# Tail of attention and routing of the last batch: final softmax division shared between GpSimd and VectorE, route limits on ScalarE, W1 splits and filler matmuls moved

A Trainium2 kernel in raw Bass, reviewed for correctness before it was run.

## The reference

~~~python
import numpy as np
import jax
import jax.numpy as jnp
def _softmax(x, axis=-1):
    return jax.nn.softmax(x, axis=axis)
def _gelu(x):
    return jax.nn.gelu(x, approximate=True)
def _silu(x):
    return jax.nn.silu(x)
def _sigmoid(x):
    return jax.nn.sigmoid(x)
def _layernorm(x, axis=-1, eps=1e-05):
    m = jnp.mean(x, axis=axis, keepdims=True)
    v = jnp.var(x, axis=axis, keepdims=True)
    return (x - m) / jnp.sqrt(v + eps)
def _scatter_add(tgt, idx, src, axis=0):
    return tgt.at[idx].add(src)
def _segment_sum(src, seg, n):
    return jax.ops.segment_sum(src, seg, n)
kernel_name = 'mk_adaln_d1_jaxref_r8_9622e4'
def setup_inputs(seed: int=0):
    np.random.seed(seed)
    _w = jnp.asarray
    def _L0_attn_setup():
        import jax, jax.numpy as jnp
        import numpy as np
        HEADS, HEAD_SIZE, FREQS, MAX_PERIOD = (16, 64, 32, 1250)
        D_MODEL = 128
        NEG_INF = -1000000000.0
        def sinusoid_embedding(seq_len, frequencies, max_period):
            pos = np.arange(seq_len, dtype=np.float64)[:, None]
            idx = np.arange(frequencies)[None, :]
            inv_freq = max_period ** (-(idx // 2 * 2) / frequencies)
            angle = pos * inv_freq
            table = np.where(idx % 2 == 0, np.sin(angle), np.cos(angle))
            return table.astype(np.float32)
        def relative_causal(scores):
            L = scores.shape[-1]
            d = jnp.clip(jnp.arange(L)[:, None] - jnp.arange(L)[None, :], 0, L - 1)
            return jnp.take_along_axis(scores, d[None, None, :, :], axis=-1)
        key = jax.random.key(seed)
        ks = jax.random.split(key, 4)
        u = np.sqrt(3.0)
        inp = jax.random.normal(ks[0], (2, 256, D_MODEL), dtype=jnp.float32)
        qkv = jax.random.uniform(ks[1], (D_MODEL, 3, HEADS, HEAD_SIZE), jnp.float32, -u, u)
        q_bias = jnp.zeros((HEADS, HEAD_SIZE), jnp.float32)
        positional = jax.random.uniform(ks[2], (FREQS, HEADS, HEAD_SIZE), jnp.float32, -u, u)
        out_kernel = jax.random.uniform(ks[3], (HEADS * HEAD_SIZE, D_MODEL), jnp.float32, -u, u)
        out_bias = jnp.zeros((D_MODEL,), jnp.float32)
        return {'input': inp, 'qkv': qkv, 'q_bias': q_bias, 'positional': positional, 'out_kernel': out_kernel, 'out_bias': out_bias}
    _L0_attn_in = _L0_attn_setup()
    def _L0_ffn_setup():
        import jax, jax.numpy as jnp
        import numpy as np
        B, S, D, H, E = (8, 256, 128, 512, 16)
        key = jax.random.key(seed)
        ks = jax.random.split(key, 4)
        sd = 1.0 / np.sqrt(D).astype(np.float32)
        sh = 1.0 / np.sqrt(H).astype(np.float32)
        return {'x': jax.random.normal(ks[0], (B, S, D), jnp.float32), 'Wg': jax.random.normal(ks[1], (D, E), jnp.float32) * sd, 'bg': jnp.zeros((E,), jnp.float32), 'W1': jax.random.normal(ks[2], (E, D, H), jnp.float32) * sd, 'b1': jnp.zeros((E, H), jnp.float32), 'W2': jax.random.normal(ks[3], (E, H, D), jnp.float32) * sh, 'b2': jnp.zeros((E, D), jnp.float32)}
    _L0_ffn_in = _L0_ffn_setup()
    _L0_c = _w((lambda *s: np.random.randn(*s).astype(np.float32) * 0.05)(8, 128))
    _L0_wmod = _w((lambda *s: np.random.randn(*s).astype(np.float32) * 0.05)(128, 6 * 128) * 128 ** (-0.5))
    _d = {'L0_attn_input': _L0_attn_in['input'], 'L0_attn_qkv': _L0_attn_in['qkv'], 'L0_attn_q_bias': _L0_attn_in['q_bias'], 'L0_attn_positional': _L0_attn_in['positional'], 'L0_attn_out_kernel': _L0_attn_in['out_kernel'], 'L0_attn_out_bias': _L0_attn_in['out_bias'], 'L0_ffn_Wg': _L0_ffn_in['Wg'], 'L0_ffn_bg': _L0_ffn_in['bg'], 'L0_ffn_W1': _L0_ffn_in['W1'], 'L0_ffn_b1': _L0_ffn_in['b1'], 'L0_ffn_W2': _L0_ffn_in['W2'], 'L0_ffn_b2': _L0_ffn_in['b2'], 'L0_c': _L0_c, 'L0_wmod': _L0_wmod}
    _x0 = _d['L0_attn_input']
    _d['L0_attn_input'] = jax.random.normal(jax.random.fold_in(jax.random.key(seed), 1), (8, 512, 128), dtype=_x0.dtype)
    del _x0
    return _d
def reference(L0_attn_input, L0_attn_qkv, L0_attn_q_bias, L0_attn_positional, L0_attn_out_kernel, L0_attn_out_bias, L0_ffn_Wg, L0_ffn_bg, L0_ffn_W1, L0_ffn_b1, L0_ffn_W2, L0_ffn_b2, L0_c, L0_wmod):
    def _L0_attn_ref(input, qkv, q_bias, positional, out_kernel, out_bias):
        import jax, jax.numpy as jnp
        import numpy as np
        HEADS, HEAD_SIZE, FREQS, MAX_PERIOD = (16, 64, 32, 1250)
        D_MODEL = 128
        NEG_INF = -1000000000.0
        def sinusoid_embedding(seq_len, frequencies, max_period):
            pos = np.arange(seq_len, dtype=np.float64)[:, None]
            idx = np.arange(frequencies)[None, :]
            inv_freq = max_period ** (-(idx // 2 * 2) / frequencies)
            angle = pos * inv_freq
            table = np.where(idx % 2 == 0, np.sin(angle), np.cos(angle))
            return table.astype(np.float32)
        def relative_causal(scores):
            L = scores.shape[-1]
            d = jnp.clip(jnp.arange(L)[:, None] - jnp.arange(L)[None, :], 0, L - 1)
            return jnp.take_along_axis(scores, d[None, None, :, :], axis=-1)
        b, s, x = input.shape
        n, h = (HEADS, HEAD_SIZE)
        w = qkv * (3.0 * x * h * n) ** (-0.25)
        q, k, v = jnp.einsum('bsx,xAnh->Abnsh', input, w)
        q = q + q_bias[:, None, :]
        a = jnp.einsum('bnqh,bnkh->bnqk', q, k) * h ** (-0.5)
        sins = jnp.asarray(np.sqrt(2.0) * sinusoid_embedding(s, FREQS, MAX_PERIOD))
        emb = jnp.einsum('sf,fnh->nsh', sins, positional * FREQS ** (-0.5))
        pos_scores = jnp.einsum('bnqh,nvh->bnqv', q, emb) * h ** (-0.5)
        a = a + relative_causal(pos_scores)
        mask = jnp.tril(jnp.ones((s, s), dtype=bool))
        a = jax.nn.softmax(jnp.where(mask, a, NEG_INF), axis=-1)
        o = jnp.einsum('bnqk,bnkh->bqnh', a, v).reshape(b, s, n * h)
        fan_in, fan_out = out_kernel.shape
        out = o @ (out_kernel * (fan_in * fan_out) ** (-0.25)) + out_bias
        return out
    def _L0_ffn_ref(x, Wg, bg, W1, b1, W2, b2):
        import jax, jax.numpy as jnp
        import numpy as np
        B, S, D, H, E = (8, 256, 128, 512, 16)
        d = x.shape[-1]
        xf = x.reshape(-1, d)
        n_tok = xf.shape[0]
        n_exp = Wg.shape[1]
        cap = -(-n_tok // n_exp)
        score = jax.nn.softmax(xf @ Wg + bg, axis=-1)
        gate = jnp.max(score, axis=-1)
        idx = jnp.argmax(score, axis=-1)
        onehot = jax.nn.one_hot(idx, n_exp, dtype=jnp.int32)
        pos = jnp.sum((jnp.cumsum(onehot, axis=0) - 1) * onehot, axis=-1)
        keep = pos < cap
        safe_pos = jnp.where(keep, pos, cap - 1)
        buf = jnp.zeros((n_exp, cap, d), x.dtype).at[idx, safe_pos].add(jnp.where(keep[:, None], xf, 0.0))
        h = jax.nn.relu(jnp.einsum('ecd,edh->ech', buf, W1) + b1[:, None, :])
        y = jnp.einsum('ech,ehd->ecd', h, W2) + b2[:, None, :]
        out = y[idx, safe_pos] * gate[:, None]
        out = jnp.where(keep[:, None], out, 0.0)
        return out.reshape(x.shape)
    x = L0_attn_input
    mod = (_silu(L0_c) @ L0_wmod).reshape(L0_c.shape[0], 6, 1, -1)
    sa, ca, ga, sb, cb, gb = (mod[:, 0], mod[:, 1], mod[:, 2], mod[:, 3], mod[:, 4], mod[:, 5])
    ga = (2 * (ga >= 0) - 1) * jnp.maximum(jnp.abs(ga), 0.25)
    gb = (2 * (gb >= 0) - 1) * jnp.maximum(jnp.abs(gb), 0.25)
    h = _layernorm(x, axis=-1) * (1 + ca) + sa
    x = x + ga * _L0_attn_ref(h, L0_attn_qkv, L0_attn_q_bias, L0_attn_positional, L0_attn_out_kernel, L0_attn_out_bias)
    h = _layernorm(x, axis=-1) * (1 + cb) + sb
    x = x + gb * _L0_ffn_ref(h, L0_ffn_Wg, L0_ffn_bg, L0_ffn_W1, L0_ffn_b1, L0_ffn_W2, L0_ffn_b2)
    return x
_drawn_inputs = setup_inputs
def setup_inputs(seed=0):
    import zlib
    import numpy as np
    out = dict(_drawn_inputs(seed))
    spreads = {'L0_attn_q_bias': (0.0, 0.8),
     'L0_attn_out_bias': (0.0, 0.32),
     'L0_ffn_bg': (0.0, 0.466),
     'L0_ffn_b1': (0.0, 0.8),
     'L0_ffn_b2': (0.0, 0.8)}
    factors = {'L0_attn_positional': 8.0}
    for name, (base, spread) in spreads.items():
        noise = np.random.default_rng([zlib.crc32(name.encode()), seed]).standard_normal(out[name].shape)
        drawn = base * np.exp(spread * noise) if base else spread * noise
        out[name] = jnp.asarray(drawn.astype(out[name].dtype))
    for name, factor in factors.items():
        out[name] = (out[name] * factor).astype(out[name].dtype)
    return out
~~~

## The kernel before

This version passed the check below.

Parts that the change does not touch are left out, as marked.

~~~python
from contextlib import ExitStack
import numpy as np
import concourse.bass as bass
from concourse import mybir
F32 = mybir.dt.float32
F32R = mybir.dt.float32r
BF16 = mybir.dt.bfloat16
U32 = mybir.dt.uint32
ALU = mybir.AluOpType
ACT = mybir.ActivationFunctionType
AX = mybir.AxisListType
P = 128
B, S, D = 8, 512, 128
HEADS, HD, FREQS = 16, 64, 32
PAIRS = HEADS // 2
NJ = B * PAIRS
TILES = B * S // P
QT = S // P
E, FF = 16, 512
CAP = B * S // E
NB = FF // P
ST = CAP // P
EPS = 1e-5
C_QKV = (3.0 * D * HD * HEADS) ** -0.25
C_OUT = (HEADS * HD * D) ** -0.25
NEG = -1e30
BIG = 3e38
WP = 2 * P + P
RW = 3 * D + 1
NOWHERE = 8 * B * S
GW = [S, 384, 384]
NSLOT = 5
EARLY = 3
LAGGING = 9
GROUPS = [[(q, 0) for q in range(4)], [(q, 1) for q in range(1, 4)], [(2, 2), (3, 2), (3, 3)]]
QOFF = [0, 128, 384, 768]
KOFF = [0, 512, 896, 1152]
PW = 1280
V_FIRST = [(0, 0), (0, 3), (0, 1), (0, 2)]
V_OF = [(0, 0, 3)] + [(0, 1, t) for t in range(4)] + [(1, 0, t) for t in range(3)]
WALL = 3 * P + 2 * FREQS
KLO = 1
TURN = [0, 1, 2, 3, 4, 5]
ORDER = [3, 2, 1, 0]
def program(nc, x_d, xt_d, wall_d, wv_d, cols_d, wo_d, bo_d, wg_d, bg_d, w1_d, w2_d, b2_d, wmod_d,
            consts_d, ktab_d, iota_d, out_d):
    ctx = ExitStack()
    with ctx:
        def sb(name, shape, dt=F32):
            return ctx.enter_context(nc.sbuf_tensor(name, shape, dt))
        def sem(name):
            return ctx.enter_context(nc.semaphore(name))
# ... lines 53 to 142 left out
        bank = [ctx.enter_context(nc.psum_tensor(f"bank{i}", [P, 512], F32)) for i in range(8)]
        scb, trb, prb, otb, opb = bank[0:2], bank[2:4], bank[4:6], bank[6], bank[7]
        free = [*trb, *prb, *scb]
        xtb = prb[1]
        half_o = [otb, scb[1]]
        V_INTO = [opb, prb[1], trb[0], trb[1]]
        xbuf = nc.dram_tensor("xbuf", [E * CAP, RW], F32).ap()
        mod_dram = nc.dram_tensor("mod_rows", [B, 3 * D], F32).ap()
        names = ("ident consts open small wall0 wall1 wall2 w_v ktab kxt wlq x0 x1 wmod wmodb misc b2 wo zero "
                 "e_silu silu wg_mm bias xtl xtb bga scr csum wgc fhi flo whi wlo wlo_k mod_mm modT mev mrow modb gates "
                 "st1 st2 rst1 rs1 xn t_x hn vhi vlo hld wv qh ql kl kt wos ol x2t t_a t_s nmr "
                 "sc tt ex rc nm tr evA evB pv oe qp qe kp ke vp ve op "
                 "dch pch va1 va2 x2 rst2 rs2 xh h2a h2 lt le lg lge lm lex oh gate gg pre prx idx scat filled x2st "
                 "xlh iota oneh h2h h2l tok xl0 xl1 xl2 xl3 xl4 thr w0 w1 w2 w3 w4 w5 w6 w7 w1h w1l tx xt xl hm hr ym y yi ysc0 ysc1 ysc2 ysc3").split()
        s = {n: sem("s_" + n) for n in names}
        class Chain:
            def __init__(self, eng, semaphore):
                self.eng, self.sem, self.n = eng, semaphore, 0
            def __call__(self, ins):
                self.n += 1
                ins.then_inc(self.sem, 1)
                self.eng.wait_ge(self.sem, self.n)
        def wait(eng, name, value):
            if value > 0:
                eng.wait_ge(s[name], value)
        def waits(eng, *pairs):
# ... lines 169 to 175 left out
        def q_raw(a0, a1, h):
            return (slice(None), slice(a0, a1), slice(h * HD, (h + 1) * HD))
        def g_of(tile, a0, a1):
            return tile[:, a0:a1, 0:2 * P].rearrange("p a (h c) -> p a h c", h=2)[:, :, :, HD:P]
        def g_mm(a0, a1):
            i = a0 // 4
            into = scb[1] if a0 == 0 else trb[i]
            return into[:, (a0 - 4 * i) * P:(a1 - 4 * i) * P].rearrange("p (a h w) -> p a h w", h=2, w=HD)
        def b_mm(a0):
            return (prb[1] if a0 == 0 else otb)[HD:P, 480:496].rearrange("p (h a) -> p h a", h=2)
        def one(tile, b, *rest):
            return tile[(slice(None), bass.ds(b, 1)) + rest]
        def down_bank(e, t):
            return bank[0] if e >= E - 2 and t == ST - 1 else bank[6 + e % 2]
        block = ctx.enter_context(nc.Block())
        @block.sync
        def _(sp):
            sp.dma_start(x[:, 0:2, :], x_d[:, 0:2, :]).then_inc(s["x0"], 16)
            sp.dma_start(smallT[:, :], cols_d).then_inc(s["small"], 16)
            sp.dma_start(ident, consts_d[:, 0:128]).then_inc(s["ident"], 16)
            sp.dma_start(h2T[HD:P, :], ktab_d).then_inc(s["ktab"], 16)
            sp.dma_start(consts[:, 512:], consts_d[:, 128:]).then_inc(s["consts"], 16)
            for h in range(2):
                sp.dma_start(kx[HD:P, h, :], ktab_d[:, 0:P]).then_inc(s["kxt"], 16)
            sp.dma_start(wall[:, 1:4, :], wall_d[:, 1:4, :]).then_inc(s["wall1"], 16)
# ... lines 201 to 214 left out
            def rows(e):
                sp.dma_start(slots[:, e % NSLOT, :, :], xbuf.rearrange("(e t p) w -> e p t w", p=P, t=ST)[e])\
                    .then_inc(s[f"xl{e % NSLOT}"], 16)
            def rows_of(e):
                return xbuf.rearrange("(e t p) w -> e p t w", p=P, t=ST)[e]
            def early_rows(e):
                sp.dma_start(slots[:, e, :, 0:D], rows_of(e)[:, :, 0:D]).then_inc(s["xlh"], 16)
            def other_columns(e):
                sp.dma_start(slots[:, e, :, D:RW], rows_of(e)[:, :, D:RW]).then_inc(s[f"xl{e}"], 16)
            def turn(b, first, last):
                if first:
# ... lines 226 to 282 left out
        def _(gp):
# ... lines 284 to 325 left out
            def modulate_last():
                for i in range(2):
                    there, n = row[:, 2 * i:2 * i + 2, 0:D], B + i
                    gp.wait_ge(s["xh"], n)
                    gp.tensor_tensor(there, xh[:, 2 * i:2 * i + 2, :], one(modb, B - 1, 1).to_broadcast([P, 2, D]),
                                     ALU.mult).then_inc(s["h2a"], 1)
                    gp.wait_ge(s["h2a"], n)
                    gp.tensor_tensor(there, there, one(modb, B - 1, 0).to_broadcast([P, 2, D]), ALU.add)\
                        .then_inc(s["h2"], 1)
            def gated(b):
                p = b - 1
                waits(gp, ("modb", 16), ("gate", b))
                gp.tensor_tensor(row[:, :, 2 * D:3 * D], rsm[:, 2, :, None].to_broadcast([P, QT, D]),
                                 one(modb, p, 2).to_broadcast([P, QT, D]), ALU.mult).then_inc(s["gg"], 1)
            def scatter(b, tiles):
                waits(gp, ("filled", 64), ("gg", b), ("h2", b), ("thr", b), ("idx", b), ("x2st", 16 * b))
                for t in tiles:
                    gp.indirect_dma_start(out=xbuf, out_offset=bass.IndirectOffsetOnAxis(ap=sidx[:, t:t + 1], axis=0),
                                          in_=row[:, t, :], in_offset=None,
                                          bounds_check=E * CAP - 1, oob_is_err=False).then_inc(s["scat"], 16)
            def low_q(j, h):
                waits(gp, ("pch", 1), ("qh", 2 * j + h + 1))
                gp.tensor_tensor(qlo[:, h, :], qx[:, h, P:S], qhi[:, h, :], ALU.subtract).then_inc(s["ql"], 1)
            def divide(j, par, h, *others):
                waits(gp, ("pch", 1), ("rc", 2 * j + h + 1), *others)
                for q in range(QT):
                    part = prob[:, par, h, QOFF[q]:QOFF[q] + P * (q + 1)]
                    end = gp.tensor_scalar(part, part, rsum[:, par, 4 * h + q:4 * h + q + 1], 1.0,
                                           ALU.mult, ALU.mult)
                end.then_inc(s["nm"], 1)
            def turn(b, first, last):
                for a in range(PAIRS):
# ... lines 358 to 376 left out
                            gated(b)
                        if a == 6:
                            scatter(b, (0, 1))
                        if a == 7:
                            scatter(b, (2, 3))
                    if not last and a == 4:
                        low(b + 1)
                    divide(j, a % 2, 0)
                    if not first and a == 2:
                        root(1, b)
                    if not (last and a == PAIRS - 1):
                        low_q(j + 1, 0)
                    divide(j, a % 2, 1, *([("scat", 64 * b)] if a == 7 and not first else []))
            low_wq(1, 4, 0, 1)
            low_wq(1, 4, 1, 2)
            low_q(0, 0)
            low_wk(1, 4, 3)
            low_wv()
            batches(turn)
            root(1, B, True)
            modulate_last()
            gp.wait_ge(s["h2"], B + 1)
            gp.wait_ge(s["xlh"], 16 * EARLY)
            scatter(B, range(QT))
            def expert(e, r):
                waits(gp, ("pch", 1), ("yi", e + 1))
                for t in range(ST):
                    gp.wait_ge(s["y"], ST * e + t + 1)
# ... lines 405 to 413 left out
        def _(act):
# ... lines 415 to 419 left out
            def high_g(a0, a1, after, name):
                act.wait_ge(s["wg_mm"], after)
                act.activation(g_of(whi, a0, a1), g_mm(a0, a1), ACT.Copy).then_inc(s[name], 1)
            def bias_g(a0, a1, after):
                act.wait_ge(s["wg_mm"], after)
                act.activation(qbias[HD:P, :, a0:a1],
                               b_mm(a0)[:, :, a0:a1], ACT.Copy, scale=1.0 / C_QKV).then_inc(s["bias"], 1)
            def high_wv():
                act.wait_ge(s["w_v"], 16)
                act.activation(wvhi[:, :], wv, ACT.Copy).then_inc(s["wv"], 1)
            def high_wo():
                act.wait_ge(s["wo"], 16)
                act.activation(wohi[:, :, :], wo, ACT.Copy).then_inc(s["wos"], 1)
            act.wait_ge(s["small"], 16)
            act.activation(silu[:, 0, :], smallT[:, 8:16], ACT.Exp, scale=-1.0).then_inc(s["e_silu"], 1)
            act.activation(qbias[0:HD, :, :], smallT[0:HD, 80:96].rearrange("p (h a) -> p h a", h=2), ACT.Copy,
                           scale=1.0 / C_QKV).then_inc(s["bias"], 1)
            act.wait_ge(s["wall0"], 16)
            act.activation(whi[:, 0, 0:2 * P].rearrange("p (h c) -> p h c", h=2)[:, :, 0:HD],
                           wall[:, 0, 0:P].rearrange("p (h d) -> p h d", h=2), ACT.Copy).then_inc(s["fhi"], 1)
            act.activation(whi[:, 0, 2 * P:3 * P], wall[:, 0, P:2 * P], ACT.Copy).then_inc(s["fhi"], 1)
            high_g(0, 1, 1, "fhi")
            bias_g(0, 1, 2)
# ... lines 443 to 457 left out
            def high_q(j, h):
                act.wait_ge(s["qe"], 2 * j + h + 1)
                act.activation(qhi[:, h, :], qx[:, h, P:S], ACT.Copy).then_inc(s["qh"], 1)
            def evac_v(n, source, g, t):
                act.wait_ge(s["vp"], n)
                act.activation(v[:, g, t, :], source[:, :], ACT.Copy).then_inc(s["ve"], 1)
            def first_step(k):
                if k == 2:
# ... lines 466 to 494 left out
            def evac_o(j):
                act.wait_ge(s["pv"], j + 1)
                act.activation(ohi[:, :], otb[:, :], ACT.Copy, scale=C_QKV * C_OUT).then_inc(s["oe"], 1)
            def token_rows(b):
                act.wait_ge(s["t_a"], b)
                wait(act, "scat", 64 * (b - 1))
                act.activation(row[:, :, D:2 * D], xtb[:, :].rearrange("p (t d) -> p t d", t=QT), ACT.Copy)\
                    .then_inc(s["x2"], 1)
            def xhat_last():
                act.wait_ge(s["x2"], B)
                act.wait_ge(s["nmr"], 1)
                for i in range(2):
                    for q in (2 * i, 2 * i + 1):
                        end = act.activation(xh[:, q, :], row[:, q, D:2 * D], ACT.Identity, bias=vare[:, 1, q:q + 1],
                                             scale=rstd[:, 1, q:q + 1])
                    end.then_inc(s["xh"], 1)
            def high_rows(i):
                act.wait_ge(s["h2"], B + i)
                act.activation(h2hi[:, 2 * i:2 * i + 2, :], row[:, 2 * i:2 * i + 2, 0:D], ACT.Copy)\
                    .then_inc(s["h2h"], 1)
            def gated_last():
                act.wait_ge(s["gate"], B)
                for t in range(QT):
                    end = act.activation(row[:, t, 2 * D:3 * D], modb[:, B - 1, 2, :], ACT.Copy,
                                         scale=rsm[:, 2, t:t + 1])
                end.then_inc(s["gg"], 1)
            def gates(b):
                act.wait_ge(s["lm"], b)
                act.activation(lgt[:, 2, :], lgt[:, 1, :], ACT.Exp).then_inc(s["lex"], 1)
            def turn(b, first, last):
                for a in range(PAIRS):
                    step(8 * b + a, a % 2, b, a, first, last)
            def step(j, par, b, a, first, last):
# ... lines 528 to 561 left out
            for h in range(2):
                act.activation(khi[HD:P, h, :], h2T[HD:P, :], ACT.Copy).then_inc(s["kt"], 1)
            def high_wq(a0, a1, h):
                act.activation(whi[q_cols(a0, a1, h)], wall[q_raw(a0, a1, h)], ACT.Copy).then_inc(s["whi"], 1)
            def high_wk(a0, a1):
                act.activation(whi[:, a0:a1, 2 * P:3 * P], wall[:, a0:a1, P:2 * P], ACT.Copy).then_inc(s["whi"], 1)
            act.wait_ge(s["modT"], 2)
            normed(0, opb)
# ... lines 570 to 575 left out
            high_q(0, 0)
            evac_k(0, 0)
            evac_k(0, 1)
            high_g(1, 4, 3, "whi")
            batches(turn)
            def high_w1(r, landed):
                act.wait_ge(s[f"w{r}"], landed)
                act.activation(w1hi[:, r % 2, :, :], w1[:, r, :, :], ACT.Copy).then_inc(s["w1h"], 1)
            for i in (1, 3, 5):
                evac_pt(NJ - 1, i, free[i])
            for i in range(2):
                half = slice(i * S // 2, (i + 1) * S // 2)
                act.wait_ge(s["pv"], NJ + i)
                act.activation(ohi[:, half], half_o[i][:, half], ACT.Copy, scale=C_QKV * C_OUT).then_inc(s["oe"], 1)
            for r in range(2):
                high_w1(r, 16)
            token_rows(B)
            xhat_last()
            gates(B)
            gated_last()
            high_rows(0)
            high_rows(1)
            def high_x(e, par):
                act.wait_ge(s["tx"], e + 1)
                act.activation(xhi[:, par, :], bank[par][:, 0:CAP], ACT.Copy).then_inc(s["xt"], 1)
            high_x(0, 0)
            for g in range(E // 8):
                for r in range(8):
                    e, par = 8 * g + r, r % 2
                    for n in range(NB):
                        act.wait_ge(s["hm"], NB * e + n + 1)
                        act.activation(hid[:, par, n, :], bank[2 + n][:, 0:CAP], ACT.Relu,
                                       bias=smallT[:, bass.ds(16 + NB * e + n, 1)]).then_inc(s["hr"], 1)
                    if e + 1 < E:
                        high_x(e + 1, 1 - par)
# ... lines 611 to 613 left out
        def _(pe):
# ... lines 615 to 786 left out
            def step(j, par, b, a, first, last):
# ... lines 788 to 791 left out
                for k in range(8):
# ... lines 793 to 831 left out
                    if first and (a, k) == (1, 7):
                        pe.wait_ge(s["misc"], 48)
                        pe.wait_ge(s["mev"], 1)
                        pe.wait_ge(s["bias"], 3)
                    if k == 7 and before:
                        weighted(j - 1, (a - 1) % PAIRS, 8 * b + 4 * ((a - 1) // 4) + 4)
# ... lines 838 to 857 left out
            pe.wait_ge(s["kt"], 4)
            def fill_in(n):
                for _ in range(n):
                    pe.matmul(prb[0][:, :], wohi[:, 0, :], wohi[:, 0:4, :].rearrange("p a d -> p (a d)"),
# ... lines 862 to 865 left out
            project_out(NJ - 2, PAIRS - 2)
            pe.wait_ge(s["evA"], NJ + 2)
            pe.wait_ge(s["evB"], 5 * (NJ - 1) + 3)
            pe.wait_ge(s["ve"], NJ)
            pe.wait_ge(s["ol"], NJ - 1)
            for i in range(2):
                for k in range(2 * i + 2):
                    c0_, c1_ = max(k * P, i * S // 2), (i + 1) * S // 2
                    for h in range(2):
                        at = (PAIRS - 1) % 4 * P + h * HD
                        last = pe.matmul(half_o[i][h * HD:(h + 1) * HD, c0_:c1_],
                                         v[:, (PAIRS - 1) // 4, k, at:at + HD],
                                         pt[:, h, KOFF[k] + c0_ - k * P:KOFF[k] + c1_ - k * P],
                                         start=(k == 0), stop=(k == 2 * i + 1))
                last.then_inc(s["pv"], 1)
            fill_in(4)
            for i in range(2):
                half = slice(i * S // 2, (i + 1) * S // 2)
                pe.wait_ge(s["ol"], NJ + i)
                for n, (w, o) in enumerate(((wohi, ohi), (wohi, olo), (wolo, ohi))):
                    end = pe.matmul(opb[:, half], w[:, PAIRS - 1, :], o[:, half], start=False, stop=(i == 1 and n == 2))
            end.then_inc(s["op"], 1)
            fill_in(2)
            turn_a_halves()
            turn_a(B)
            logits_last()
            fill_in(12)
            pe.wait_ge(s["x2"], B)
            places(B)
            def early_start(e):
                for t in range(ST):
                    pe.matmul(bank[e % 2][:, t * P:(t + 1) * P], slots[:, e, t, 0:D], ident,
                              start=(t == 0), stop=False)
            def early_first():
                for q in range(QT):
                    pe.wait_ge(s["h2"], B + q // 2)
                    pe.wait_ge(s["oneh"], q + 1)
                    last = pe.matmul(bank[0][:, 0:CAP], row[:, q, 0:D], onehot[0][:, q, :],
                                     start=False, stop=(q == QT - 1))
                last.then_inc(s["tx"], 1)
            def early_end(e):
                pe.wait_ge(s["oneh"], QT * (e + 1))
                pe.wait_ge(s["h2l"], 1)
                for i, part in enumerate((h2hi, h2lo)):
                    for q in range(QT):
                        last = pe.matmul(bank[e % 2][:, 0:CAP], part[:, q, :], onehot[e][:, q, :],
                                         start=False, stop=(i == 1 and q == QT - 1))
                last.then_inc(s["tx"], 1)
            pe.wait_ge(s["xlh"], 16 * EARLY)
            early_start(0)
            early_start(1)
# ... lines 917 to 919 left out
            def turn_e(e, r):
                for t in range(ST):
                    last = pe.transpose(bank[r % 2][:, t * P:(t + 1) * P], slots[:, e % NSLOT, t, 0:D], ident)
                last.then_inc(s["tx"], 1)
            def hidden(e, r):
                pe.wait_ge(s["w1l"], e + 1)
                pe.wait_ge(s["xl"], e + 1)
                par = r % 2
                for n in range(NB):
                    for i, (w, x_) in enumerate(((w1hi, xhi), (w1lo, xhi), (w1hi, xlo))):
                        last = pe.matmul(bank[2 + n][:, 0:CAP], w[:, par, n, :], x_[:, par, :],
                                         start=(i == 0), stop=(i == 2))
                    last.then_inc(s["hm"], 1)
            def hidden_first():
                pe.wait_ge(s["w1l"], 1)
                pe.wait_ge(s["xt"], 1)
                for n in range(NB):
                    for i, w in enumerate((w1hi, w1lo)):
                        pe.matmul(bank[2 + n][:, 0:CAP], w[:, 0, n, :], xhi[:, 0, :], start=(i == 0), stop=False)
                pe.wait_ge(s["xl"], 1)
                for n in range(NB):
                    pe.matmul(bank[2 + n][:, 0:CAP], w1hi[:, 0, n, :], xlo[:, 0, :], start=False, stop=True)\
# ... lines 942 to 971 left out
        def _(dve):
# ... lines 973 to 1052 left out
            def recip(j, par, h):
                dve.wait_ge(s["ex"], 8 * j + 4 * h + 4)
                dve.reciprocal(rsum[:, par, 4 * h:4 * h + 4], sums[:, par, 4 * h:4 * h + 4]).then_inc(s["rc"], 1)
            def evac_q(j, a, h):
                dve.wait_ge(s["qp"], 2 * j + h + 1)
                dve.scalar_tensor_tensor(qx[:, h, :], prb[h][:, :], qbias[:, h, a:a + 1], qtab,
                                         ALU.add, ALU.mult).then_inc(s["qe"], 1)
            def low_k(j, h):
                dve.wait_ge(s["ke"], 2 * j + h + 1)
                dve.scalar_tensor_tensor(klo[0:HD, h, :], prb[0][h * HD:(h + 1) * HD, :], C_QKV, khi[0:HD, h, :],
                                         ALU.mult, ALU.subtract).then_inc(s["kl"], 1)
            def low_o(j):
                dve.wait_ge(s["oe"], j + 1)
                dve.scalar_tensor_tensor(olo[:, :], otb[:, :], C_QKV * C_OUT, ohi[:, :], ALU.mult, ALU.subtract)\
                    .then_inc(s["ol"], 1)
            def low_o_half(i):
                half = slice(i * S // 2, (i + 1) * S // 2)
                dve.wait_ge(s["oe"], NJ + i)
                dve.scalar_tensor_tensor(olo[:, half], half_o[i][:, half], C_QKV * C_OUT, ohi[:, half],
                                         ALU.mult, ALU.subtract).then_inc(s["ol"], 1)
            def residual_half(i):
                half = slice(i * S // 2, (i + 1) * S // 2)
                dve.wait_ge(s["xtb"], B)
                dve.wait_ge(s["op"], NJ)
                dve.scalar_tensor_tensor(h2T[:, half], opb[:, half], modT[:, 4, B - 1:B], h2T[:, half],
                                         ALU.mult, ALU.add).then_inc(s["x2t"], 1)
            def residual(b):
                dve.wait_ge(s["gates"], 2)
# ... lines 1081 to 1084 left out
            def stats2(b, tiles=range(QT)):
                dve.wait_ge(s["x2"], b)
                for q in tiles:
                    end = stats_of(1, q, row[:, q, D:2 * D])
                if q == QT - 1:
                    end.then_inc(s["st2"], 1)
                    dve.wait_ge(s["st2"], b)
            def stats_last():
                for i in range(2):
                    dve.wait_ge(s["t_s"], i + 1)
                    for q in (2 * i, 2 * i + 1):
                        end = stats_of(1, q, trb[i][:, q * P:(q + 1) * P])
                end.then_inc(s["st2"], 1)
                dve.wait_ge(s["st2"], B)
            def mean_last():
                dve.wait_ge(s["rs2"], B)
                dve.scalar_tensor_tensor(vare[:, 1, :], mom[:, 1, :, 0], -1.0, rstd[:, 1, :], ALU.mult, ALU.mult)\
                    .then_inc(s["nmr"], 1)
            def xhat2(b, tiles=range(QT)):
                dve.wait_ge(s["rs2"], b)
                for q in tiles:
                    end = dve.tensor_scalar(xh[:, q, :], row[:, q, D:2 * D], mom[:, 1, q, 0:1],
                                            rstd[:, 1, q:q + 1], ALU.subtract, ALU.mult)
                if q == QT - 1:
                    end.then_inc(s["xh"], 1)
            te = lambda t: t.rearrange("p (t e) -> p t e", e=E)
            each = lambda t: t[:, :, None].to_broadcast([P, QT, E])
            lmax, esum, gate, emax, where, late, tmp1, tmp2 = (rsm[:, i, :] for i in range(8))
            def logits_out(b):
                dve.wait_ge(s["lt"], b)
                wait(dve, "lex", b - 1)
                dve.tensor_copy(lT, xtb[:, 0:P]).then_inc(s["le"], 1)
            def gating(b, source=xtb[:, 0:P], w=2 * E):
                dve.wait_ge(s["lg"], b)
                dve.tensor_tensor(te(lgt[:, 0, :]), source.rearrange("p (t w) -> p t w", w=w)[:, :, 0:E],
                                  each(rstd[:, 1, :]), ALU.mult).then_inc(s["lge"], 1)
                dve.wait_ge(s["lge"], b)
                link(dve.tensor_tensor(te(lgt[:, 0, :]), te(lgt[:, 0, :]),
                                       c0[:, b - 1:b, :].to_broadcast([P, QT, E]), ALU.add))
                link(dve.tensor_reduce(lmax, te(lgt[:, 0, :]), AX.X, ALU.max))
                dve.tensor_tensor(te(lgt[:, 1, :]), te(lgt[:, 0, :]), each(lmax), ALU.subtract).then_inc(s["lm"], 1)
            def choice(b):
                dve.wait_ge(s["lm"], b)
                link(dve.scalar_tensor_tensor(te(lgt[:, 3, :]), te(lgt[:, 1, :]), 0.0,
                                              desc[:, None, :].to_broadcast([P, QT, E]), ALU.is_ge, ALU.mult))
                link(dve.tensor_reduce(emax, te(lgt[:, 3, :]), AX.X, ALU.max))
                dve.tensor_tensor(te(oh16[:, :]), te(lgt[:, 3, :]), each(emax), ALU.is_equal).then_inc(s["oh"], 1)
            def gate_of(b):
                dve.wait_ge(s["lex"], b)
                link(dve.tensor_reduce(esum, te(lgt[:, 2, :]), AX.X, ALU.add))
                dve.reciprocal(gate, esum).then_inc(s["gate"], 1)
            def place(b):
                dve.wait_ge(s["pre"], b)
                link(dve.tensor_tensor(te(lgt[:, 0, :]), te(xtb[:, 0:QT * E]),
                                       base[:, None, :].to_broadcast([P, QT, E]), ALU.add))
                dve.tensor_tensor(base[:, :], base[:, :], xtb[:, QT * E:(QT + 1) * E], ALU.add).then_inc(s["prx"], 1)
                dve.wait_ge(s["prx"], b)
                link(dve.tensor_tensor(lgt[:, 0, :], lgt[:, 0, :], oh16[:, :], ALU.mult))
                link(dve.tensor_reduce(where, te(lgt[:, 0, :]), AX.X, ALU.add))
            def token_numbers(b):
                wait(dve, "scat", 64 * (b - 1))
                dve.tensor_copy(row[:, :, 3 * D:RW], token[:, bass.ds((b - 1) * QT, QT)][:, :, None])\
                    .then_inc(s["thr"], 1)
            def limits(b):
                link(dve.tensor_scalar(tmp1, emax, -float(CAP), float((E + 1) * CAP), ALU.mult, ALU.add))
            def route(b):
                link(dve.tensor_tensor(late, where, tmp1, ALU.is_ge))
                dve.scalar_tensor_tensor(sidx[:, :], late, float(NOWHERE), where, ALU.mult, ALU.add)\
                    .then_inc(s["idx"], 1)
            def token_last():
                dve.wait_ge(s["scat"], 64 * (B - 1))
                dve.tensor_copy(row[:, :, 3 * D:RW], token[:, (B - 1) * QT:B * QT][:, :, None]).then_inc(s["thr"], 1)
            def limits_last(b):
                dve.wait_ge(s["oh"], b)
                dve.tensor_scalar(tmp1, emax, -float(CAP), float((E + 1) * CAP), ALU.mult, ALU.add)\
                    .then_inc(s["tok"], 1)
            def one_of(e, q):
                source = where if e == 0 else tmp2
                dve.tensor_scalar(onehot[e][:, q, :], iota[:, e * CAP:(e + 1) * CAP], source[:, q:q + 1], None,
                                  ALU.is_equal).then_inc(s["oneh"], 1)
            def route_last(b):
                dve.wait_ge(s["iota"], 16)
                dve.wait_ge(s["tok"], 1)
                dve.tensor_tensor(late, where, tmp1, ALU.is_ge).then_inc(s["tok"], 1)
                one_of(0, 0)
                dve.wait_ge(s["tok"], 2)
                dve.scalar_tensor_tensor(tmp2, late, float(NOWHERE), where, ALU.mult, ALU.add).then_inc(s["tok"], 1)
                one_of(0, 1)
                dve.wait_ge(s["tok"], 3)
                dve.tensor_copy(sidx[:, :], tmp2).then_inc(s["idx"], 1)
                one_of(0, 2)
                one_of(0, 3)
            def rows_low():
                dve.wait_ge(s["h2h"], 2)
                dve.tensor_tensor(h2lo, row[:, :, 0:D], h2hi, ALU.subtract).then_inc(s["h2l"], 1)
            def gate_weights(i):
                spread = lambda t: t.rearrange("p (b e) -> p b e", e=E)
                if i == 0:
                    dve.wait_ge(s["modT"], 3)
                    dve.memset(ones32, 1.0).then_inc(s["scr"], 1)
                    dve.memset(wgc[:, :, E:2 * E], 0.0).then_inc(s["scr"], 1)
                    for half, m in ((0, 3), (1, 2)):
                        dve.tensor_tensor(spread(scaled[:, half * B * E:(half + 1) * B * E]),
# ... lines 1188 to 1193 left out
                dve.scalar_tensor_tensor(wgc[:, :, 0:E], spread(xtb[:, 0:B * E]), -1.0 / D, spread(scaled[:, 0:B * E]),
                                         ALU.mult, ALU.add).then_inc(s["wgc"], 1)
                dve.tensor_tensor(c0[:, :, :], spread(xtb[:, B * E:2 * B * E]),
                                  bg[:, None, :].to_broadcast([P, B, E]), ALU.add).then_inc(s["wgc"], 1)
                dve.tensor_scalar(bga[:, :], modT[:, 4, :], bo[:, 0:1], None, ALU.mult).then_inc(s["bga"], 1)
            def modulation(i):
                if i == 0:
# ... lines 1201 to 1209 left out
                else:
                    link(dve.tensor_scalar(size, size, 0.25, None, ALU.max))
                    dve.scalar_tensor_tensor(g_, sign, -1.0, size, ALU.add, ALU.mult).then_inc(s["gates"], 1)
            def before_attention(n, a, k):
                if n == 1:
# ... lines 1215 to 1292 left out
            def first_step(k):
                if k == 4:
                    dve.wait_ge(s["bias"], 3)
                if k == 6:
                    dve.tensor_scalar(base[:, :], desc, -float(CAP), float(E * CAP), ALU.mult, ALU.add)\
# ... lines 1298 to 1305 left out
            dve.wait_ge(s["open"], 1)
            dve.wait_ge(s["bias"], 2)
            evac_q(0, 0, 0)
            evac_q(0, 0, 1)
            low_k(0, 0)
            low_g(1, 4, "whi", 4, "wlo")
            batches(turn)
            def low_w1(e, par):
                slot = e % 8
                dve.wait_ge(s["w1h"], e + 1)
                dve.tensor_tensor(w1lo[:, par, :, :].rearrange("p n d -> p (n d)"),
                                  w1[:, bass.ds(slot, 1), :, :].rearrange("p r n d -> p (r n d)"),
                                  w1hi[:, par, :, :].rearrange("p n d -> p (n d)"), ALU.subtract)\
                    .then_inc(s["w1l"], 1)
            low_o(NJ - 2)
            for i in (0, 2, 4):
                evac_pt(NJ - 1, i, free[i])
            for i in range(2):
                low_o_half(i)
            low_w1(0, 0)
            for i in range(2):
                residual_half(i)
            stats_last()
            aggregate(1, B)
            add_eps(1, B)
            low_w1(1, 1)
            token_last()
            mean_last()
            gating(B, otb[:, 0:QT * E], E)
            for part in (choice, limits_last, gate_of, place, route_last):
                part(B)
            def low_x(e, par):
                dve.wait_ge(s["xt"], e + 1)
                dve.tensor_tensor(xlo[:, par, :], bank[par][:, 0:CAP], xhi[:, par, :], ALU.subtract)\
                    .then_inc(s["xl"], 1)
            def output(e, t0=0, t1=ST):
                r, width = e % 4, (t1 - t0) * P
                if t0 == 0:
                    wait(dve, f"ysc{r}", 32 * (e // 4))
                    if e == 0:
                        dve.wait_ge(s["scat"], 64 * B)
                        dve.wait_ge(s["b2"], 16)
                    if e < EARLY:
                        dve.wait_ge(s[f"xl{e}"], 16)
                    dve.tensor_copy(yidx[:, r, :], slots[:, e % NSLOT, :, 3 * D]).then_inc(s["yi"], 1)
                dve.wait_ge(s["ym"], ST * e + t1)
                rows = ye[r][:, t0:t1, :]
                link(dve.tensor_tensor(rows, down_bank(e, t0)[:, t0 * P:t1 * P].rearrange("p (t d) -> p t d", d=D),
                                       one(b2, e, slice(None)).to_broadcast([P, t1 - t0, D]), ALU.add))
                link(dve.tensor_tensor(rows, rows, slots[:, e % NSLOT, t0:t1, 2 * D:3 * D], ALU.mult))
                dve.tensor_tensor(rows, rows, slots[:, e % NSLOT, t0:t1, D:2 * D], ALU.add).then_inc(s["y"], t1 - t0)
            one_of(1, 0)
            one_of(1, 1)
# ... lines 1359 to 1415 left out
def kernel(**inputs):
# ... lines 1417 to 1422 left out
    for name, a in laid + [("consts", consts), ("ktab", ktab), ("iota", iota)]:
        a = np.ascontiguousarray(a)
        arrays[f"in_{name}"] = a
        args.append(nc.dram_tensor(f"in_{name}", a.shape, mybir.dt.from_np(a.dtype), kind="ExternalInput").ap())
    out = nc.dram_tensor("out_0", (B, S, D), F32, kind="ExternalOutput").ap()
# ... lines 1428 to 1431 left out
~~~

## The change

The change shortens the serial stretch between the last attention pair and the routing of the last batch. VectorE takes the division of the last pair's second head from GpSimd, so the two heads are normalised side by side, and ScalarE computes the capacity limits that VectorE used to compute. The W1 hi/lo splits, the token numbers and the mean term move into slots where their engines would otherwise wait. Filler matmuls now stand between the two halves of the last output projection.

~~~diff
--- before.py
+++ after.py
@@ -152,9 +152,9 @@
                  "e_silu silu wg_mm bias xtl xtb bga scr csum wgc fhi flo whi wlo wlo_k mod_mm modT mev mrow modb gates "
                  "st1 st2 rst1 rs1 xn t_x hn vhi vlo hld wv qh ql kl kt wos ol x2t t_a t_s nmr "
                  "sc tt ex rc nm tr evA evB pv oe qp qe kp ke vp ve op "
                  "dch pch va1 va2 x2 rst2 rs2 xh h2a h2 lt le lg lge lm lex oh gate gg pre prx idx scat filled x2st "
-                 "xlh iota oneh h2h h2l tok xl0 xl1 xl2 xl3 xl4 thr w0 w1 w2 w3 w4 w5 w6 w7 w1h w1l tx xt xl hm hr ym y yi ysc0 ysc1 ysc2 ysc3").split()
+                 "xlh iota oneh h2h h2l lim tok xl0 xl1 xl2 xl3 xl4 thr w0 w1 w2 w3 w4 w5 w6 w7 w1h w1l tx xt xl hm hr ym y yi ysc0 ysc1 ysc2 ysc3").split()
         s = {n: sem("s_" + n) for n in names}
         class Chain:
             def __init__(self, eng, semaphore):
                 self.eng, self.sem, self.n = eng, semaphore, 0
@@ -184,8 +184,9 @@
         def b_mm(a0):
             return (prb[1] if a0 == 0 else otb)[HD:P, 480:496].rearrange("p (h a) -> p h a", h=2)
         def one(tile, b, *rest):
             return tile[(slice(None), bass.ds(b, 1)) + rest]
+        lmax, esum, gate, emax, where, late, tmp1, tmp2 = (rsm[:, i, :] for i in range(8))
         def down_bank(e, t):
             return bank[0] if e >= E - 2 and t == ST - 1 else bank[6 + e % 2]
         block = ctx.enter_context(nc.Block())
         @block.sync
@@ -385,9 +386,12 @@
                     if not first and a == 2:
                         root(1, b)
                     if not (last and a == PAIRS - 1):
                         low_q(j + 1, 0)
-                    divide(j, a % 2, 1, *([("scat", 64 * b)] if a == 7 and not first else []))
+                    if last and a == PAIRS - 1:
+                        gp.wait_ge(s["scat"], 64 * b)
+                    else:
+                        divide(j, a % 2, 1, *([("scat", 64 * b)] if a == 7 and not first else []))
             low_wq(1, 4, 0, 1)
             low_wq(1, 4, 1, 2)
             low_q(0, 0)
             low_wk(1, 4, 3)
@@ -511,8 +515,12 @@
             def high_rows(i):
                 act.wait_ge(s["h2"], B + i)
                 act.activation(h2hi[:, 2 * i:2 * i + 2, :], row[:, 2 * i:2 * i + 2, 0:D], ACT.Copy)\
                     .then_inc(s["h2h"], 1)
+            def limits_last():
+                act.wait_ge(s["oh"], B)
+                act.activation(tmp1, emax, ACT.Copy, scale=-float(CAP), bias=float((E + 1) * CAP))\
+                    .then_inc(s["lim"], 1)
             def gated_last():
                 act.wait_ge(s["gate"], B)
                 for t in range(QT):
                     end = act.activation(row[:, t, 2 * D:3 * D], modb[:, B - 1, 2, :], ACT.Copy,
@@ -584,15 +592,15 @@
             for i in (1, 3, 5):
                 evac_pt(NJ - 1, i, free[i])
             for i in range(2):
                 half = slice(i * S // 2, (i + 1) * S // 2)
+                high_w1(i, 16)
                 act.wait_ge(s["pv"], NJ + i)
                 act.activation(ohi[:, half], half_o[i][:, half], ACT.Copy, scale=C_QKV * C_OUT).then_inc(s["oe"], 1)
-            for r in range(2):
-                high_w1(r, 16)
             token_rows(B)
             xhat_last()
             gates(B)
+            limits_last()
             gated_last()
             high_rows(0)
             high_rows(1)
             def high_x(e, par):
@@ -877,11 +885,12 @@
                                          v[:, (PAIRS - 1) // 4, k, at:at + HD],
                                          pt[:, h, KOFF[k] + c0_ - k * P:KOFF[k] + c1_ - k * P],
                                          start=(k == 0), stop=(k == 2 * i + 1))
                 last.then_inc(s["pv"], 1)
-            fill_in(4)
             for i in range(2):
                 half = slice(i * S // 2, (i + 1) * S // 2)
+                if i:
+                    fill_in(2)
                 pe.wait_ge(s["ol"], NJ + i)
                 for n, (w, o) in enumerate(((wohi, ohi), (wohi, olo), (wolo, ohi))):
                     end = pe.matmul(opb[:, half], w[:, PAIRS - 1, :], o[:, half], start=False, stop=(i == 1 and n == 2))
             end.then_inc(s["op"], 1)
@@ -1096,9 +1105,8 @@
                         end = stats_of(1, q, trb[i][:, q * P:(q + 1) * P])
                 end.then_inc(s["st2"], 1)
                 dve.wait_ge(s["st2"], B)
             def mean_last():
-                dve.wait_ge(s["rs2"], B)
                 dve.scalar_tensor_tensor(vare[:, 1, :], mom[:, 1, :, 0], -1.0, rstd[:, 1, :], ALU.mult, ALU.mult)\
                     .then_inc(s["nmr"], 1)
             def xhat2(b, tiles=range(QT)):
                 dve.wait_ge(s["rs2"], b)
@@ -1108,17 +1116,18 @@
                 if q == QT - 1:
                     end.then_inc(s["xh"], 1)
             te = lambda t: t.rearrange("p (t e) -> p t e", e=E)
             each = lambda t: t[:, :, None].to_broadcast([P, QT, E])
-            lmax, esum, gate, emax, where, late, tmp1, tmp2 = (rsm[:, i, :] for i in range(8))
             def logits_out(b):
                 dve.wait_ge(s["lt"], b)
                 wait(dve, "lex", b - 1)
                 dve.tensor_copy(lT, xtb[:, 0:P]).then_inc(s["le"], 1)
             def gating(b, source=xtb[:, 0:P], w=2 * E):
                 dve.wait_ge(s["lg"], b)
                 dve.tensor_tensor(te(lgt[:, 0, :]), source.rearrange("p (t w) -> p t w", w=w)[:, :, 0:E],
                                   each(rstd[:, 1, :]), ALU.mult).then_inc(s["lge"], 1)
+                if b == B:
+                    mean_last()
                 dve.wait_ge(s["lge"], b)
                 link(dve.tensor_tensor(te(lgt[:, 0, :]), te(lgt[:, 0, :]),
                                        c0[:, b - 1:b, :].to_broadcast([P, QT, E]), ALU.add))
                 link(dve.tensor_reduce(lmax, te(lgt[:, 0, :]), AX.X, ALU.max))
@@ -1153,27 +1162,23 @@
                     .then_inc(s["idx"], 1)
             def token_last():
                 dve.wait_ge(s["scat"], 64 * (B - 1))
                 dve.tensor_copy(row[:, :, 3 * D:RW], token[:, (B - 1) * QT:B * QT][:, :, None]).then_inc(s["thr"], 1)
-            def limits_last(b):
-                dve.wait_ge(s["oh"], b)
-                dve.tensor_scalar(tmp1, emax, -float(CAP), float((E + 1) * CAP), ALU.mult, ALU.add)\
-                    .then_inc(s["tok"], 1)
             def one_of(e, q):
                 source = where if e == 0 else tmp2
                 dve.tensor_scalar(onehot[e][:, q, :], iota[:, e * CAP:(e + 1) * CAP], source[:, q:q + 1], None,
                                   ALU.is_equal).then_inc(s["oneh"], 1)
             def route_last(b):
                 dve.wait_ge(s["iota"], 16)
+                one_of(0, 0)
+                dve.wait_ge(s["lim"], 1)
+                dve.tensor_tensor(late, where, tmp1, ALU.is_ge).then_inc(s["tok"], 1)
+                one_of(0, 1)
                 dve.wait_ge(s["tok"], 1)
-                dve.tensor_tensor(late, where, tmp1, ALU.is_ge).then_inc(s["tok"], 1)
-                one_of(0, 0)
+                dve.scalar_tensor_tensor(tmp2, late, float(NOWHERE), where, ALU.mult, ALU.add).then_inc(s["tok"], 1)
+                one_of(0, 2)
                 dve.wait_ge(s["tok"], 2)
-                dve.scalar_tensor_tensor(tmp2, late, float(NOWHERE), where, ALU.mult, ALU.add).then_inc(s["tok"], 1)
-                one_of(0, 1)
-                dve.wait_ge(s["tok"], 3)
                 dve.tensor_copy(sidx[:, :], tmp2).then_inc(s["idx"], 1)
-                one_of(0, 2)
                 one_of(0, 3)
             def rows_low():
                 dve.wait_ge(s["h2h"], 2)
                 dve.tensor_tensor(h2lo, row[:, :, 0:D], h2hi, ALU.subtract).then_inc(s["h2l"], 1)
@@ -1316,24 +1321,30 @@
                 dve.tensor_tensor(w1lo[:, par, :, :].rearrange("p n d -> p (n d)"),
                                   w1[:, bass.ds(slot, 1), :, :].rearrange("p r n d -> p (r n d)"),
                                   w1hi[:, par, :, :].rearrange("p n d -> p (n d)"), ALU.subtract)\
                     .then_inc(s["w1l"], 1)
+            def divide_last():
+                dve.wait_ge(s["rc"], 2 * NJ)
+                for q in range(QT):
+                    part = prob[:, 1, 1, QOFF[q]:QOFF[q] + P * (q + 1)]
+                    end = dve.tensor_scalar(part, part, rsum[:, 1, 4 + q:5 + q], None, ALU.mult)
+                end.then_inc(s["nm"], 1)
+            divide_last()
             low_o(NJ - 2)
             for i in (0, 2, 4):
                 evac_pt(NJ - 1, i, free[i])
+            token_last()
             for i in range(2):
+                low_w1(i, i)
                 low_o_half(i)
-            low_w1(0, 0)
             for i in range(2):
                 residual_half(i)
             stats_last()
             aggregate(1, B)
             add_eps(1, B)
-            low_w1(1, 1)
-            token_last()
-            mean_last()
+            dve.wait_ge(s["rs2"], B)
             gating(B, otb[:, 0:QT * E], E)
-            for part in (choice, limits_last, gate_of, place, route_last):
+            for part in (choice, gate_of, place, route_last):
                 part(B)
             def low_x(e, par):
                 dve.wait_ge(s["xt"], e + 1)
                 dve.tensor_tensor(xlo[:, par, :], bank[par][:, 0:CAP], xhi[:, par, :], ALU.subtract)\
~~~

## The check

The check is the build for the chip, then a run in the instruction-level simulator with its race detector on. The run must end, and the outputs must be finite and agree with the reference within bounds. The ways it can end:

A. it passes
B. a data race: two accesses to the same memory (SBUF, PSUM or DRAM) that nothing orders, a PSUM bank conflict among them
C. a semaphore race: a wait that different increments can meet, or an increment or clear that is not ordered with a wait and can change what the wait sees
D. deadlock or hang: instructions wait on each other for ever, whether the build finds the cycle, the simulator stops, or the run times out
E. NaN or inf turns up in an output or on the way
F. wrong values: finite, but they differ from the reference by more than the check allows
G. a read of memory that was never written or still holds another tile's data, or an access out of bounds
H. the build refuses the kernel: no space, an operand or instruction that the hardware rules do not allow, or a check of the builder such as low-precision accumulation
I. the chip stops the program with an error

## The review, before the run

**Least trusted: semaphore `nm`.** Until now only GpSimd incremented it, once per `divide`, so value 2j+h+1 meant that head h of pair j was divided. In the last step GpSimd now runs `divide(j, a % 2, 0)` and replaces the second division with `gp.wait_ge(s["scat"], 64 * b)`. VectorE's `divide_last` adds the remaining increment. With NJ = 64, GpSimd gives 127 and VectorE 1. The total of 128 is right, so nothing hangs.

Intermediate values are the problem. GpSimd's division of (63, 0) should bring `nm` to 127. VectorE's division of (63, 1) can bring it from 126 to 127 instead.

Search for an edge that puts VectorE's increment after GpSimd's:
- `divide_last` waits only on `rc` 128, which VectorE raises itself in `recip`.
- `recip` waits on `ex` from ScalarE. Nothing shown makes those last exponentials depend on GpSimd's division of head 0.
- After that division, GpSimd's last step has no increment except `nm` itself.
- VectorE's first evacuation of pair 63, `evac_pt(NJ - 1, i, free[i])`, comes after `divide_last`. The wait `evA >= NJ + 2` confirms that no VectorE evacuation of that pair happens earlier.

The two increments are therefore unordered. Value 126 is safe, because ScalarE evacuated pair 62, whose transposes needed it, before the last exponentials that `recip` waits for.

The PE's wait is in lines left out. There are three `GROUPS` per head, six banks in `free`, and one increment per head. That fits a wait of 2j+h+1 before each head's transposes. A wait for 127 can then be met by the wrong engine, and the PE may transpose `prob[:, 1, 0]` while GpSimd is still scaling it. Likely timing favours GpSimd, since four more exponentials precede VectorE's start, but timing is not ordering. Only a single wait for 128 would make this safe.

**Checked and found safe**
- `divide_last` indices: pair 63 has par 1, and `rsum[:, 1, 4 + q:5 + q]` is head 1. `recip` has already waited for all eight `ex`.
- `row` reuse: `scat` reaches 64·7 = 448 after batch 7's scatters. `modulate_last` and `token_last` both follow a wait for 448. Those scatters need nothing that VectorE does after `token_last`.
- `limits_last`: `emax` is complete through `link` before `oh`, and `lim` orders `tmp1` into `late`. Its values are multiples of 256 up to 4352, hence exact. The scale and bias are the free affine described in the Trainium skill's "ScalarE: Activation LUTs".
- ScalarE order: `gates` gives `lex` before `limits_last` waits for `oh`, so `gate_of` is not blocked.
- `tok`: two increments, both from VectorE, with waits 1 and 2. `one_of(0, ·)` reads `where`; `tmp2` is complete before experts 1 and 2 use it.
- `mean_last`: the `rs2` wait now precedes `gating`, and `gating` needs `lg`. By the order shown, `logits_last` comes before the PE's `x2` wait, so `nmr` closes no cycle.
- W1: `high_w1(i)` precedes the `pv` wait and `low_w1(i, i)` waits for `w1h` i+1. This is acyclic if the W1 loads are early. Storage shared by `w1hi` or `w1lo` with `pt` or `v` would be a hazard; the allocations are not visible.
- `fill_in(2)` writes `prb[0]`, whose evacuation the `evA` wait covers. `opb` is another bank.
- One more semaphore leaves the total near 140, below the 256 on the core, of which some are reserved. `rsm` views at program scope are still the same slices.

**Chances:** A 27, B 11, C 53, D 3, E 1, F 2, G 1, H 2, I 0.

Forecast: C

## The result

The version failed with a semaphore race.

~~~text
SemaphoreRace: DVE (I-15238) increments semaphore 165:s_nm from 127 to 128 and is not ordered after PE (I-10943)'s wait for it >= 127, which can be met by Pool (I-1762) (incremented it to 127) and also by this update: on hardware the wait may pass after either.
~~~

## The repair

A later version passed the same check. Against the failing version:

~~~diff
--- before.py
+++ after.py
@@ -147,19 +147,19 @@
         half_o = [otb, scb[1]]
         V_INTO = [opb, prb[1], trb[0], trb[1]]
         xbuf = nc.dram_tensor("xbuf", [E * CAP, RW], F32).ap()
         mod_dram = nc.dram_tensor("mod_rows", [B, 3 * D], F32).ap()
         names = ("ident consts open small wall0 wall1 wall2 w_v ktab kxt wlq x0 x1 wmod wmodb misc b2 wo zero "
                  "e_silu silu wg_mm bias xtl xtb bga scr csum wgc fhi flo whi wlo wlo_k mod_mm modT mev mrow modb gates "
                  "st1 st2 rst1 rs1 xn t_x hn vhi vlo hld wv qh ql kl kt wos ol x2t t_a t_s nmr "
                  "sc tt ex rc nm tr evA evB pv oe qp qe kp ke vp ve op "
                  "dch pch va1 va2 x2 rst2 rs2 xh h2a h2 lt le lg lge lm lex oh gate gg pre prx idx scat filled x2st "
-                 "xlh iota oneh h2h h2l lim tok xl0 xl1 xl2 xl3 xl4 thr w0 w1 w2 w3 w4 w5 w6 w7 w1h w1l tx xt xl hm hr ym y yi ysc0 ysc1 ysc2 ysc3").split()
+                 "xlh iota oneh h2h h2l lim nml tok xl0 xl1 xl2 xl3 xl4 thr w0 w1 w2 w3 w4 w5 w6 w7 w1h w1l tx xt xl hm hr ym y yi ysc0 ysc1 ysc2 ysc3").split()
         s = {n: sem("s_" + n) for n in names}
         class Chain:
             def __init__(self, eng, semaphore):
                 self.eng, self.sem, self.n = eng, semaphore, 0
             def __call__(self, ins):
                 self.n += 1
                 ins.then_inc(self.sem, 1)
                 self.eng.wait_ge(self.sem, self.n)
         def wait(eng, name, value):
@@ -701,19 +701,22 @@
                 if q == 0:
                     last = pe.matmul(out, qx[:, h, 0:P], kx[:, h, :], start=True, stop=True)
                 else:
                     for i, (a, b) in enumerate(((qhi, khi), (qhi, klo), (qlo, khi))):
                         last = pe.matmul(out, a[:, h, (q - 1) * P:q * P], b[:, h, 0:P * (q + 1)],
                                          start=(i == 0), stop=(i == 2))
                 last.then_inc(s["sc"], 1)
             def transpose_group(out, j, par, h, g):
                 if g == 0:
-                    pe.wait_ge(s["nm"], 2 * j + h + 1)
+                    if (j, h) == (NJ - 1, 1):
+                        pe.wait_ge(s["nml"], 1)
+                    else:
+                        pe.wait_ge(s["nm"], 2 * j + h + 1)
                 if j == 0 and g < 2:
                     pe.wait_ge(s["ve"], 3 + g)
                 for n, (q, k) in enumerate(GROUPS[g]):
                     last = pe.transpose(out[:, n * P:(n + 1) * P],
                                         prob[:, par, h, QOFF[q] + k * P:QOFF[q] + (k + 1) * P], ident)
                 last.then_inc(s["tr"], 1)
             def transposes(j, par, h, g):
                 i = 3 * h + g
                 if i >= 2:
@@ -1321,19 +1324,19 @@
                 dve.tensor_tensor(w1lo[:, par, :, :].rearrange("p n d -> p (n d)"),
                                   w1[:, bass.ds(slot, 1), :, :].rearrange("p r n d -> p (r n d)"),
                                   w1hi[:, par, :, :].rearrange("p n d -> p (n d)"), ALU.subtract)\
                     .then_inc(s["w1l"], 1)
             def divide_last():
                 dve.wait_ge(s["rc"], 2 * NJ)
                 for q in range(QT):
                     part = prob[:, 1, 1, QOFF[q]:QOFF[q] + P * (q + 1)]
                     end = dve.tensor_scalar(part, part, rsum[:, 1, 4 + q:5 + q], None, ALU.mult)
-                end.then_inc(s["nm"], 1)
+                end.then_inc(s["nml"], 1)
             divide_last()
             low_o(NJ - 2)
             for i in (0, 2, 4):
                 evac_pt(NJ - 1, i, free[i])
             token_last()
             for i in range(2):
                 low_w1(i, i)
                 low_o_half(i)
             for i in range(2):
~~~

## Which parts matter

Each of these was run through the same check:

- only the part of the repair at lines 156 to 156 (from `"xlh iota oneh h2h h2l lim tok xl0 xl1 xl2 xl3 xl4 thr w0 w1 w2 w3 w4 `) of the failing version: failed with a semaphore race, as before
- the repair without its part at lines 710 to 710 (from `pe.wait_ge(s["nm"], 2 * j + h + 1)`) of the failing version: deadlocked ("DeadlockException: Deadlock detected! / simulate(): machine quiescent with 48 timeline(s) still parked — deadlock: /   core 0 I-10954: parked on DeviceAcquire { device: Engine { engine: PE, component: WAIT_STAGE }, role: OTHER, parts: DeviceParts { mask: 65535, mode: 0 } }")
- the repair without its part at lines 1330 to 1330 (from `end.then_inc(s["nm"], 1)`) of the failing version: failed with a semaphore race, as before

## Why

**The fault.** Semaphore `nm` tells the PE that a head's softmax rows have been divided. In the earlier version only GpSimd raised it, once per `divide`, so a value of 2j+h+1 named exactly one head of one pair. The change gives the last increment to VectorE. GpSimd's last step replaces its second `divide` with `gp.wait_ge(s["scat"], 64 * b)`, and VectorE's `divide_last` ends with `end.then_inc(s["nm"], 1)`.

**The arithmetic.** NJ is 64, so the last pair is j = 63. The PE's wait, printed in the repair as `pe.wait_ge(s["nm"], 2 * j + h + 1)`, asks for 127 before the transposes of (63, 0) and for 128 before those of (63, 1). GpSimd supplies 127 increments and VectorE one. The total is right, so the wait for 128 could still be met.

The meaning of 127 is lost. `divide_last` waits only for `rc` at 2·NJ = 128. VectorE raises `rc` itself in `recip`, after ScalarE's exponentials. No printed line makes VectorE wait for GpSimd's division of (63, 0). VectorE may therefore take `nm` from 126 to 127, and the PE's wait would then pass on behalf of head 0 while GpSimd has not finished it.

The message says the same. In the simulated run Pool incremented `nm` to 127 and DVE took it from 127 to 128. DVE's update is not ordered after the PE's wait for 127, so it could have met that wait instead.

**The repair.** It has three connected parts.
- A new semaphore name, `nml`. Alone it failed as before, because nothing used it.
- `divide_last` now increments `nml`. With this part missing, the same race came back: VectorE still adds to `nm` while the PE still waits for 127 on it. This is the part that removes the second writer.
- `transpose_group` waits for `nml` at 1 when `(j, h) == (NJ - 1, 1)`, and for `nm` otherwise. With this part missing, the run deadlocked. In code order the PE reaches its wait for `nm` at 128 before the transposes of (63, 1). GpSimd's increments stop at 127 and VectorE's goes to `nml`, so nothing is left to meet that wait.

This is a cure and does not merely quiet the checker. Every value of `nm` again has one writer, GpSimd in program order, and `nml` has one increment and one meaning. The two divisions stay unordered, which is harmless because they touch different heads of `prob`.

The change's other parts, among them `limits_last` and `lim`, the W1 splits, `token_last`, `mean_last` and the `fill_in` moves, are left untouched by the repair. They have no part in this failure.

**Not settled.** The runs do not show VectorE actually arriving first, nor a wrong output. One PE wait for 128 before either head of the last pair should also remove the ambiguity, at the cost of making head 0 wait for head 1 (not run).

## On a chip

It could do harm on a chip: if VectorE's increment came first, the PE could transpose `prob[:, 1, 0]` while GpSimd was still scaling it, and the last pair's attention weights could be wrong, with nothing in the code to report it. This rests on the code and on the Trainium skill's "Trainium Architecture — The Big Picture", which states that the engines run in parallel and synchronise only through semaphores. No run shows how often that order would occur.

## The review in hindsight

The review was right. The deciding step was to treat a correct total (127 + 1 = 128) as insufficient and to ask which engine could supply the value 127. It then searched for an edge from GpSimd's division of head 0 to `divide_last` and found only `rc`, which VectorE raises itself. The PE's wait was not printed. The review inferred its form from one increment per head, and the repair's context confirms that form.

Two flaws are real but small. "Only a single wait for 128 would make this safe" is too narrow, since the repair keeps a wait per head and gives the second writer its own semaphore. The remark that "Likely timing favours GpSimd" matches the order in the message. It did not weigh that `scatter(b, (2, 3))` stands in GpSimd's code before `divide(j, a % 2, 0)` at a = 7: its waits ask for the values that `scatter(b, (0, 1))` already waited for at a = 6, but issuing its two indirect DMAs could still make GpSimd late.

## What to carry to other kernels

When work moves from one engine to another, look at each semaphore that the moved work increments: if another engine still increments it, the final count can be right while an intermediate value no longer says whose work is done. For every wait below the total, list which increments could supply that value and find the edge that orders them. If there is none, give the new producer its own semaphore and change the increment and every wait that counted on it together; here, one without the other gave the old race or a deadlock.
